# A change to a kernel

A Trainium2 kernel in raw Bass for eight cores. Each change is traced through the code before it is run; then its result is given, and at the end why.

## The inputs

From the reference program:

~~~python
kernel_name = 'mk_sandwich_d1_jaxref_1024_bd904d'
def setup_inputs(seed: int = 0):
    np.random.seed(seed)
    _w = jnp.asarray
    def _L0_attn_setup():
        import jax, jax.numpy as jnp
        import numpy as np
        B, N, E = (2, 2048, 1024)
        H, D = (16, 64)
        BASE = 10000.0
        EPS = 1e-05
        def _lrpe(x, offset=0):
            x = jax.nn.silu(x)
            b, n, h, d = x.shape
            inv_freq = BASE ** (-(jnp.arange(d // 2, dtype=jnp.float32) * 2.0) / d)
            pos = jnp.arange(n, dtype=jnp.float32) + offset
            ang = pos[:, None] * inv_freq[None, :]
            cos = jnp.cos(ang)[None, :, None, :].astype(x.dtype)
            sin = jnp.sin(ang)[None, :, None, :].astype(x.dtype)
            x1, x2 = (x[..., :d // 2], x[..., d // 2:])
            return jnp.concatenate([x1 * cos - x2 * sin, x1 * sin + x2 * cos], axis=-1)
        key = jax.random.key(seed)
        ks = jax.random.split(key, 8)
        std = 0.02
        return {'x': jax.random.normal(ks[0], (B, N, E), dtype=jnp.float32), 'Wq': jax.random.normal(ks[1], (E, E), dtype=jnp.float32) * std, 'Wk': jax.random.normal(ks[2], (E, E), dtype=jnp.float32) * std, 'Wv': jax.random.normal(ks[3], (E, E), dtype=jnp.float32) * std, 'Wo': jax.random.normal(ks[4], (E, E), dtype=jnp.float32) * std, 'Wg1': jax.random.normal(ks[5], (E, D), dtype=jnp.float32) * std, 'Wg2': jax.random.normal(ks[6], (D, E), dtype=jnp.float32) * std, 'gamma': jnp.ones((E,), dtype=jnp.float32), 'beta': jnp.zeros((E,), dtype=jnp.float32)}
    _L0_attn_in = _L0_attn_setup()
    def _L0_ffn_setup():
        import jax, jax.numpy as jnp
        import numpy as np
        B, F, D, H, E, K = (4, 2048, 1024, 2048, 8, 2)
        key = jax.random.key(seed)
        ks = jax.random.split(key, 9)
        sc = lambda k, shape, fan_in: jax.random.normal(k, shape, jnp.float32) * fan_in ** (-0.5)
        return {'x': jax.random.normal(ks[0], (B, F, D), jnp.float32), 'rw1': sc(ks[1], (D, D), D), 'rb1': jnp.zeros((D,), jnp.float32), 'rw2': sc(ks[2], (D, E), D), 'rb2': jnp.zeros((E,), jnp.float32), 'ew1': sc(ks[3], (E, D, H), D), 'eb1': jnp.zeros((E, H), jnp.float32), 'ew2': sc(ks[4], (E, H, D), H), 'eb2': jnp.zeros((E, D), jnp.float32)}
    _L0_ffn_in = _L0_ffn_setup()
    _d = {
        "L0_attn_x": _L0_attn_in["x"],
        "L0_attn_Wq": _L0_attn_in["Wq"],
        "L0_attn_Wk": _L0_attn_in["Wk"],
        "L0_attn_Wv": _L0_attn_in["Wv"],
        "L0_attn_Wo": _L0_attn_in["Wo"],
        "L0_attn_Wg1": _L0_attn_in["Wg1"],
        "L0_attn_Wg2": _L0_attn_in["Wg2"],
        "L0_attn_gamma": _L0_attn_in["gamma"],
        "L0_attn_beta": _L0_attn_in["beta"],
        "L0_ffn_rw1": _L0_ffn_in["rw1"],
        "L0_ffn_rb1": _L0_ffn_in["rb1"],
        "L0_ffn_rw2": _L0_ffn_in["rw2"],
        "L0_ffn_rb2": _L0_ffn_in["rb2"],
        "L0_ffn_ew1": _L0_ffn_in["ew1"],
        "L0_ffn_eb1": _L0_ffn_in["eb1"],
        "L0_ffn_ew2": _L0_ffn_in["ew2"],
        "L0_ffn_eb2": _L0_ffn_in["eb2"],
    }
    _x0 = _d["L0_attn_x"]
    _d["L0_attn_x"] = jax.random.normal(jax.random.fold_in(jax.random.key(seed), 1), (8, 4096, 1024), dtype=_x0.dtype)
    del _x0
    return _d
~~~

## The kernel

This version passes the check below. Parts that the changes do not touch are left out, as marked.

~~~python
import numpy as np
import ml_dtypes
from contextlib import ExitStack
import concourse.bass as bass
import concourse.mybir as mybir
from concourse.bass_utils import run_bass_kernel_spmd
F32 = mybir.dt.float32
BF16 = mybir.dt.bfloat16
U32 = mybir.dt.uint32
AF = mybir.ActivationFunctionType
ALU = mybir.AluOpType
AX = mybir.AxisListType
NB, NTOK, E = 8, 4096, 1024
H, D = 16, 64
C = 128
NCH = NTOK // C
KT = E // 128
NEXP, DH = 8, 2048
KT2 = DH // 128
EPS = 1e-5
RBASE = 10000.0
UNIT = 128
TB = 2 * UNIT
NPAIR, NSINGLE = 32, 7
NBLK = NPAIR + NSINGLE
NEVEN = 20
FIRST1 = 25
NCOL = 2 * NEVEN
NPAD = TB
NROW = NEXP * NTOK + NBLK * TB
NIT = NCH + 3
GROUPS = [(4 * g, 4) for g in range(7)] + [(28, 3), (31, 1)]
NG = len(GROUPS)
NX = 7
NT = 3
NL = 8
NY = 12
SKIP = 4096
# ... lines 39 to 51 left out
class Steps:
    def __init__(self, eng, sem):
        self.eng, self.sem, self.n = eng, sem, 0
    def done(self, inst):
        inst.then_inc(self.sem, 1)
        self.n += 1
    def wait(self):
        self.eng.wait_ge(self.sem, self.n)
def transpose_order():
    uses = [("ln", 0)]
    for i in range(NIT):
        for kind, c in (("t", i - 3), ("o", i - 2), ("ln", i + 1), ("q", i), ("k", i)):
            if 0 <= c < NCH and (kind, c) != ("ln", 0):
                uses.append((kind, c))
    return {use: n + 1 for n, use in enumerate(uses)}
def group_of(c):
    return next(g for g, (first, n) in enumerate(GROUPS) if first <= c < first + n)
def r1_tiles(i):
    if i < 6:
        return None, ()
    if i >= NCH:
        return 6 + i - NCH, range(4 if i == NCH else 0, KT)
    m = (i - 6) % 4 * 2
    return (i - 6) // 4, (m, m + 1)
def logits_group(i):
    if i > NCH:
        return 6 + i - NCH - 1
    return (i - 10) // 4 if i >= 10 and (i - 10) % 4 == 0 else None
def ranks_group(i):
    return (i - 11) // 4 if i >= 11 and (i - 11) % 4 == 0 and i < NCH else None
def ranks_late(i):
    return 6 + i - NCH - 1 if i > NCH else None
def count(n, buffers):
    return len(range(n, NCH, buffers))
def halves(b):
    return (1,) if b >= FIRST1 and b % 2 == 1 else (0, 1)
def upto(b):
    return sum(len(halves(n)) for n in range(b))
def nth(b, j):
    return upto(b) + halves(b).index(j) + 1
def pairs_upto(b):
    return sum(len(halves(n)) == 2 for n in range(b))
def user_of(b, j):
    return b - 1 if j in halves(b - 1) else b - 2
def sums_of(b, j):
    return j if len(halves(b)) == 2 else 0
def same_parity(b):
    return sum(len(halves(n)) for n in range(b % 2, b + 1, 2))
TR = transpose_order()
def build():
    nc = bass.Bass("TRN2", target_bir_lowering=False)
    dt = nc.dram_tensor
    x = dt("x", [NTOK, E], F32, kind="ExternalInput")
    Wq = dt("Wq", [E, E], F32, kind="ExternalInput")
    Wk = dt("Wk", [E, E], F32, kind="ExternalInput")
    Wv = dt("Wv", [E, E], F32, kind="ExternalInput")
    Wo = dt("Wo", [E, E], F32, kind="ExternalInput")
    Wg1 = dt("Wg1", [E, D], F32, kind="ExternalInput")
    Wg2 = dt("Wg2", [D, E], F32, kind="ExternalInput")
    gamma_fm = dt("gamma_fm", [128, KT], F32, kind="ExternalInput")
    beta_fm = dt("beta_fm", [128, KT], F32, kind="ExternalInput")
    rw1 = dt("rw1", [E, E], F32, kind="ExternalInput")
    rb1_fm = dt("rb1_fm", [128, KT], F32, kind="ExternalInput")
    rw2 = dt("rw2", [E, NEXP], F32, kind="ExternalInput")
    rb2_b = dt("rb2_b", [128, NEXP], F32, kind="ExternalInput")
    ew1 = dt("ew1", [NEXP * 128, KT * DH], F32, kind="ExternalInput")
    eb1_rows = dt("eb1_rows", [NEXP * 128, KT2], F32, kind="ExternalInput")
    ew2 = dt("ew2", [NEXP * 128, KT2 * E], F32, kind="ExternalInput")
    eb2 = dt("eb2", [NEXP, E], F32, kind="ExternalInput")
    cosr = dt("cosr", [C, NCH * 32], F32, kind="ExternalInput")
    sinr = dt("sinr", [C, NCH * 32], F32, kind="ExternalInput")
    triu_in = dt("triu", [C, C], F32, kind="ExternalInput")
    ltri_in = dt("ltri", [C, C], F32, kind="ExternalInput")
    ident_in = dt("ident", [C, C], F32, kind="ExternalInput")
    out = dt("out", [NTOK, E], F32, kind="ExternalOutput")
    x1s = dt("x1s", [NTOK, E], F32, kind="Internal")
    ts_ = dt("ts", [NTOK + NPAD, E], BF16, kind="Internal")
    ys = dt("ys", [NTOK + NPAD, E], F32, kind="Internal")
    slots = dt("slots", [NROW, 3], F32, kind="Internal")
    w1s = dt("w1s", [NEXP * 128, KT * DH], BF16, kind="Internal")
    w2s = dt("w2s", [NEXP * 128, KT2 * E], BF16, kind="Internal")
    with ExitStack() as ctx:
        def sb(name, shape, d):
            return ctx.enter_context(nc.sbuf_tensor(name, shape, d))
        def ps(name, shape, d):
            return ctx.enter_context(nc.psum_tensor(name, shape, d))
        def sem(name):
            return ctx.enter_context(nc.semaphore(name))
        half = KT * DH
        wA = sb("wA", [128, 2 * half], BF16)
        wB = sb("wB", [128, 2 * half], BF16)
        w1b = [wA[:, 0:half], wB[:, 0:half]]
        w2b = [wA[:, half:2 * half], wB[:, half:2 * half]]
        def square(w, n):
            return w[:, n * KT * E:(n + 1) * KT * E].rearrange("p (k n) -> p k n", k=KT)
# ... lines 147 to 154 left out
        def carver():
            taken = [0]
            def take(n, d=BF16):
                o, m = taken[0], n * (2 if d == F32 else 1)
                taken[0] = o + m
                v = scr[:, o:o + m]
                return v.bitcast(F32) if d == F32 else v
            return take
# ... lines 163 to 184 left out
        used = [0]
        def temp(n, d=F32):
            o = used[0]
            m = n if d == F32 else n // 2
            used[0] = o + m
            return room[:, o:o + m] if d == F32 else room[:, o:o + m].bitcast(d)
        cmp = temp(NEXP * 32, BF16).rearrange("p (x i) -> p x i", x=NEXP)
        nn = temp(2 * NEXP).rearrange("p (a x) -> p a x", a=2)
        Sn = temp(NEXP)
        cum = temp(2 * NEXP).rearrange("p (a x) -> p a x", a=2)
        wgt = temp(2 * NEXP).rearrange("p (a x) -> p a x", a=2)
        m1, qq = temp(1), temp(1)
        G = temp(2 * NCOL * 8, BF16).rearrange("p (a c x) -> p a c x", a=2, x=8)
        Gn = temp(2 * NCOL * 8, BF16).rearrange("p (a c x) -> p a c x", a=2, x=8)
        es = temp(2 * NCOL).rearrange("p (a c) -> p a c", a=2)
        ss = temp(2 * NCOL).rearrange("p (a c) -> p a c", a=2)
        isS, bey, ee, vv, tt, same, wf = [temp(NCOL) for _ in range(7)]
        fS = temp(8)
        take = carver()
        xg = [take(2 * E).rearrange("p (a n) -> p a n", a=2) for _ in range(2)]
        xT = [take(KT * TB).rearrange("p (k t) -> p k t", k=KT) for _ in range(2)]
        hT = take(KT2 * TB).rearrange("p (k t) -> p k t", k=KT2)
        yo = take(2 * E, F32).rearrange("p (a n) -> p a n", a=2)
        eb2b = [take(E, F32) for _ in range(2)]
        x1x = take(5 * E, F32).rearrange("p (a n) -> p a n", a=5)
        take = carver()
# ... lines 211 to 213 left out
        def x1_of(c):
            if c < 24:
                return x1h[c // 8][:, c % 8, :], c // 8
            return (x1x[:, c - 24, :], 3) if c < 29 else (x1l[:, c - 29, :], 4)
# ... lines 218 to 253 left out
        kk = sb("kk", [128, 2, NCOL], F32)
        rR = sb("rR", [128, NCOL], F32)
        oS = sb("oS", [128, 8], F32)
        pcol = sb("pcol", [128, 1], F32)
        ones8 = sb("ones8", [128, NEXP], F32)
        lidx = sb("lidx", [128, NCOL], U32)
        lidx1 = sb("lidx1", [128, 8], U32)
        eidx = sb("eidx", [128, NCOL], U32)
        bidx = sb("bidx", [128, NCOL], U32)
        widx = sb("widx", [128, NCOL], U32)
        lst = [sb(f"lst{i}", [128, 2, 3], F32) for i in range(NL)]
        eb1b = [sb(f"eb1b{i}", [128, KT2], F32) for i in range(4)]
        init = og[:, 0:768].rearrange("p (i c) -> p i c", c=3)
        zero = sb("zero", [128, E // 2], F32)
        zpad = rt
        pa = ps("pa", [128, 1024], F32)
        pb = ps("pb", [128, 1024], F32)
        pc = ps("pc", [128, 1024], F32)
        pT = ps("pT", [128, KT, C], BF16)
        pS = ps("pS", [128, 512], F32)
# ... lines 274 to 285 left out
        t_out = [sem(f"t_out{n}") for n in range(NT)]
        y_zero = sem("y_zero")
        cast0_out = [sem("cast0_out0"), sem("cast0_out1")]
        cast_out = sem("cast_out")
        list_out, pad_out = sem("list_out"), sem("pad_out")
# ... lines 291 to 317 left out
        w1_in = [sem("w1_in0"), sem("w1_in1")]
        w2_in = [sem("w2_in0"), sem("w2_in1")]
        w1_pre, w2_pre = sem("w1_pre"), sem("w2_pre")
# ... lines 321 to 329 left out
        def prog_sync(e):
# ... lines 331 to 349 left out
            e.dma_start(ts_[NTOK:NTOK + NPAD, :].rearrange("(p a) n -> p (a n)", a=2), zb
                        ).then_inc(pad_out, 16)
            for a in range(2):
                e.dma_start(ys[NTOK + a * 128:NTOK + (a + 1) * 128, :], zpad).then_inc(pad_out, 16)
            e.wait_ge(v_init, 3)
            e.wait_ge(wv_in, 16)
            for c in range(4, NX):
                e.dma_start(xb[c], x[c * C:(c + 1) * C, :]).then_inc(x_in[c], 16)
            for i in range(NIT):
                c = i - 3
                if c >= 0:
                    e.wait_ge(t_done, c + 1)
                    e.dma_start(ts_[c * C:(c + 1) * C, :], tb[c % NT]).then_inc(t_out[c % NT], 16)
                c = i - 2
                if 0 <= c < NCH:
# ... lines 365 to 375 left out
                if i == NCH:
                    e.wait_ge(cast0_out[0], 16)
                    e.wait_ge(k_mm, NCH)
                    e.dma_start(w1b[0], w1s[0:128, :]).then_inc(w1_pre, 16)
                if i == NIT - 1:
                    e.wait_ge(cast0_out[1], 16)
                    e.wait_ge(v_mm, NCH)
                    e.wait_ge(ao_mm, NCH)
                    e.dma_start(w2b[0], w2s[0:128, :]).then_inc(w2_pre, 16)
            for n in range(NX):
                e.wait_ge(x1_out[n], 16 * count(n, NX))
            x1v = x1s[:, :].rearrange("(c p) n -> p c n", p=C)
            e.wait_ge(h_mm, KT2 * (NBLK - 1))
            e.dma_start(x1x, x1v[:, 24:29, :]).then_inc(x1_in[3], 16)
            e.dma_start(x1h[0], x1v[:, 0:8, :]).then_inc(x1_in[0], 16)
            e.wait_ge(o_mm, upto(NBLK - 1))
            e.dma_start(x1h[1], x1v[:, 8:16, :]).then_inc(x1_in[1], 16)
            e.wait_ge(h_mm, KT2 * NBLK)
            e.dma_start(x1h[2], x1v[:, 16:24, :]).then_inc(x1_in[2], 16)
            e.wait_ge(y_add[0], 16 * NBLK)
# ... lines 396 to 403 left out
        def prog_gpsimd(e):
            def load(dst, src, signal):
                e.dma_start(dst, src[:, :].rearrange("(k p) n -> p k n", p=128)
                            ).then_inc(signal, 16)
            e.dma_start(identbf[:, :], ident_in[:, :]).then_inc(id_in, 16)
            load(Wq_bf, Wq, wq_in)
# ... lines 410 to 418 left out
            def rstd(kind, n, eps, nmr):
                e.wait_ge(mv_done[kind], n)
                step.done(e.tensor_scalar(ve[:, kind, 1:2], mv[:, kind, 1:2], eps, None, ALU.add))
                step.done(e.tensor_scalar(ve[:, kind, 0:1], mv[:, kind, 0:1], -1.0, None, ALU.mult))
                step.wait()
                step.done(e.tensor_tensor(rs[:, kind, 0:1], ve[:, kind, 1:2], mhalf[:, :], ALU.pow))
                step.wait()
                e.tensor_tensor(nmr, ve[:, kind, 0:1], rs[:, kind, 0:1], ALU.mult
                                ).then_inc(rs_done[kind], 1)
            step.done(e.memset(mhalf[:, :], -0.5))
            step.wait()
            rstd(X, 1, EPS, rs[:, X, 1:2])
            iu = init.bitcast(U32)
# ... lines 432 to 458 left out
            def scatter(c):
                g = group_of(c)
                if c == 0:
                    e.wait_ge(list_out, 32)
                    e.wait_ge(g_init, 17)
                if c == GROUPS[g][0]:
                    e.wait_ge(ridx_done, g + 1)
                    e.wait_ge(pay_done, g + 1)
                for k in range(2):
                    e.indirect_dma_start(
                        slots[:, :], bass.IndirectOffsetOnAxis(ridx[:, c, k:k + 1], 0),
                        pay[:, c, k, :], None).then_inc(slot_out, 16)
            for i in range(NIT):
                if i + 1 < NCH:
                    e.wait_ge(ln1_done, i + 1)
                    rstd(X, i + 2, EPS, rs[:, X, 1:2])
                if i % 2 == 0 and i < 4 * NEXP:
                    n = i // 4
                    rows = slice(n * 128, (n + 1) * 128)
                    signal = cast_out if n else cast0_out[i // 2 % 2]
                    if i % 4 == 0:
                        e.dma_start(w1s[rows, :], ew1[rows, :], max_dma_last_dim=8192
                                    ).then_inc(signal, 16)
                    else:
                        e.dma_start(w2s[rows, :], ew2[rows, :], max_dma_last_dim=8192
                                    ).then_inc(signal, 16)
                if 12 <= i < NCH:
                    scatter(i - 12)
                elif i in (NCH, NCH + 1):
                    for n in range(2):
                        scatter(20 + 2 * (i - NCH) + n)
                elif i == NIT - 1:
                    for c in range(24, 28):
                        scatter(c)
                c = i
# ... lines 494 to 520 left out
            for q in range(NCH // 2):
# ... lines 522 to 526 left out
                step.done(e.tensor_scalar(ve[:, k, 0], mv[:, k, 0], -1.0, None, ALU.mult))
                step.wait()
                step.done(e.tensor_tensor(rs[:, k, 0], ve[:, k, 1],
                                          mhalf[:, :].to_broadcast([128, 2]), ALU.pow))
                step.wait()
                step.done(e.tensor_tensor(ve[:, k, 0], ve[:, k, 0], rs[:, k, 0], ALU.mult))
                step.wait()
                e.tensor_tensor(rs[:, k, 1], ve[:, k, 0], nm3[:, 2 * q:2 * q + 2], ALU.add
                                ).then_inc(frs_done, 1)
        def blocks_gpsimd(e):
            last_row, last_token = e.to_reg(NEXP * 128 - 1), e.to_reg(NTOK + NPAD - 1)
            last_expert = e.to_reg(NEXP - 1)
            def list_in(b):
                if len(halves(b)) == 2:
                    e.indirect_dma_start(
                        lst[b % NL][:, :, :].rearrange("p a c -> p (a c)"), None,
                        slots[:, :].rearrange("(r a) c -> r (a c)", a=2),
                        bass.IndirectOffsetOnAxis(lidx[:, b:b + 1], 0)).then_inc(lst_in[b % NL], 16)
                else:
                    n = (b - FIRST1) // 2
                    e.indirect_dma_start(
                        lst[b % NL][:, 1, :], None, slots[:, :],
                        bass.IndirectOffsetOnAxis(lidx1[:, n:n + 1], 0)).then_inc(lst_in[b % NL], 16)
            def tokens_in(b):
                e.wait_ge(lst_in[b % NL], 16 * (b // NL + 1))
                ids = lst[b % NL][:, :, :].bitcast(U32)
                for j in halves(b):
                    e.indirect_dma_start(
                        xg[b % 2][:, j, :], None, ts_[:, :],
                        bass.IndirectOffsetOnAxis(ids[:, j, 0:1], 0)).then_inc(xg_in[b % 2], 16)
            def bias1_in(b):
                e.indirect_dma_start(
                    eb1b[b % 4][:, :], None, eb1_rows[:, :],
                    bass.IndirectOffsetOnAxis(eidx[:, b:b + 1], 0)).then_inc(eb1_in[b % 4], 16)
            def bias2_in(b):
                e.indirect_dma_start(
                    eb2b[b % 2], None, eb2[:, :],
                    bass.IndirectOffsetOnAxis(bidx[:, b:b + 1], 0),
                    bounds_check=last_expert, oob_is_err=False).then_inc(eb2_in[b % 2], 16)
            def weights_in(b, dst, table, signal):
                e.indirect_dma_start(
                    dst[b % 2], None, table[:, :],
                    bass.IndirectOffsetOnAxis(widx[:, b:b + 1], 0),
                    bounds_check=last_row, oob_is_err=False).then_inc(signal[b % 2], 16)
            e.wait_ge(table_done, 1)
            e.wait_ge(slot_out, 16 * 2 * NCH)
            for b in range(4):
                list_in(b)
            for b in range(2):
                bias1_in(b)
            e.wait_ge(pad_out, 48)
            for n in range(NT):
                e.wait_ge(t_out[n], 16 * count(n, NT))
            tokens_in(0)
            e.wait_ge(cast_out, 16 * 2 * (NEXP - 1))
            e.wait_ge(r1_mm, NG * KT)
            weights_in(1, w1b, w1s, w1_in)
            e.wait_ge(w1_pre, 16)
            weights_in(0, w1b, w1s, w1_in)
            tokens_in(1)
            e.wait_ge(w2_pre, 16)
            weights_in(0, w2b, w2s, w2_in)
            for n in range(NX):
                e.wait_ge(x1_out[n], 16 * count(n, NX))
            e.wait_ge(l_mm, NG)
            weights_in(1, w2b, w2s, w2_in)
            for b in range(2):
                bias2_in(b)
            e.wait_ge(y_zero, 16 * NCH)
            for b in range(NBLK):
                if b + 4 < NBLK:
                    list_in(b + 4)
                if b + 2 < NBLK:
                    if b >= 2:
                        e.wait_ge(h_ev, KT2 * (b - 1))
                    bias1_in(b + 2)
                    e.wait_ge(xt_mm, upto(b + 1))
                    e.wait_ge(base_done, upto(b + 1))
                    tokens_in(b + 2)
                    e.wait_ge(h_mm, KT2 * (b + 1))
                    weights_in(b + 2, w1b, w1s, w1_in)
                if b > 0:
                    e.wait_ge(y_add[0], 16 * b)
                    e.wait_ge(y_add[1], 16 * pairs_upto(b))
                ids = lst[b % NL][:, :, :].bitcast(U32)
                for j in halves(b):
                    n = sums_of(b, j)
                    e.wait_ge(o_ev, nth(b, j))
                    e.indirect_dma_start(
                        ys[:, :], bass.IndirectOffsetOnAxis(ids[:, j, 0:1], 0), yo[:, n, :], None,
                        bounds_check=last_token, compute_op=ALU.add).then_inc(y_add[n], 16)
                if b + 2 < NBLK:
                    weights_in(b + 2, w2b, w2s, w2_in)
                    bias2_in(b + 2)
        def prog_tensor(e):
            def transposes(src, kind, c):
                n = TR[(kind, c)]
                e.wait_ge(tr_ev, n - 1)
                for j in range(KT):
                    t = e.transpose(pT[:, j, :], src[:, j * 128:(j + 1) * 128], identbf[:, :])
                t.then_inc(tr_mm, 1)
            def project(dst, lhs, w, signal):
                for nh in range(2):
                    for k in range(KT):
                        m = e.matmul(dst[:, nh * 512:(nh + 1) * 512], lhs[:, k, :],
                                     w[:, k, nh * 512:(nh + 1) * 512],
                                     start=(k == 0), stop=(k == KT - 1))
                m.then_inc(signal, 1)
            def energies(c, a):
                for j in range(4):
                    tile = 4 * a + j
                    for par in range(2):
                        rows = slice(64 * par, 64 * par + 64)
                        col = par * 512 + j * 128
                        m = e.matmul(pa[:, col:col + 128], kT[rows, tile, :], qT[rows, tile, :],
                                     start=True, stop=True)
                m.then_inc(en_mm, 1)
# ... lines 644 to 804 left out
        def logits(e, g):
            e.wait_ge(l_ev, g)
            for s in range(GROUPS[g][1]):
                for k in range(KT):
                    mm = e.matmul(pl[:, s * NEXP:(s + 1) * NEXP], r1b[:, k, s * C:(s + 1) * C],
                                  rw2_bf[:, k, :], start=(k == 0), stop=(k == KT - 1))
            mm.then_inc(l_mm, 1)
        def ranks(e, g):
# ... lines 813 to 826 left out
            e.matmul(at, ones128[:, :], carry[:, :].unsqueeze(1).to_broadcast([128, n, NEXP]),
                     start=False, stop=True, skip_group_check=True).then_inc(rank_mm, 1)
        def blocks_tensor(e):
            e.wait_ge(x1_done, NCH)
            e.wait_ge(tr_ev, len(TR))
            e.wait_ge(sbf_done, 2 * NCH)
            for b in range(NBLK):
                if b == 0:
                    tokens_t(e, 0)
                    e.wait_ge(table_done, 1)
                if b == 0:
                    e.wait_ge(w1_pre, 16)
                e.wait_ge(w1_in[b % 2], 16 * (b // 2 + 1))
                e.wait_ge(xt_ev, upto(b + 1))
                if b > 0:
                    e.wait_ge(o_ev, nth(user_of(b, 0), 0))
                cols = slice(halves(b)[0] * C, TB)
                for m in range(KT2):
                    n = b * KT2 + m
                    if n >= 4:
                        e.wait_ge(h_ev, n - 3)
                    for k in range(KT):
                        mm = e.matmul(ph[m % 4][:, cols],
                                      w1b[b % 2][:, k * DH + m * 128:k * DH + (m + 1) * 128],
                                      xT[b % 2][:, k, cols], start=(k == 0), stop=(k == KT - 1))
                    mm.then_inc(h_mm, 1)
                if b + 1 < NBLK:
                    tokens_t(e, b + 1)
                if b == 0:
                    e.wait_ge(w2_pre, 16)
                e.wait_ge(w2_in[b % 2], 16 * (b // 2 + 1))
                e.wait_ge(h_ev, KT2 * (b + 1) - 2)
                for j in halves(b):
                    if b > 0 and j == 1:
                        e.wait_ge(o_ev, upto(b))
                    for nh in range(2):
                        for k in range(KT2):
                            if j == halves(b)[0] and nh == 0 and k == KT2 - 2:
                                e.wait_ge(h_ev, KT2 * (b + 1))
                            mm = e.matmul(po[j][:, nh * 512:(nh + 1) * 512],
                                          hT[:, k, j * C:(j + 1) * C],
# ... lines 868 to 870 left out
        def tokens_t(e, b):
            e.wait_ge(xg_in[b % 2], 16 * same_parity(b))
            for j in halves(b):
                if b > 0:
                    e.wait_ge(xt_ev, nth(user_of(b, j), j))
                for k in range(KT):
                    t = e.transpose(pt[j][:, k, :], xg[b % 2][:, j, k * 128:(k + 1) * 128],
                                    identbf[:, :])
                t.then_inc(xt_mm, 1)
        def prog_scalar(e):
            def norm(dst, src, kind, n, signal):
                e.wait_ge(rs_done[kind], n)
                e.activation(dst, src, AF.Identity, bias=rs[:, kind, 1:2], scale=rs[:, kind, 0:1]
                             ).then_inc(signal, 1)
            def evict_t(dst, kind, c):
                e.wait_ge(tr_mm, TR[(kind, c)])
                e.copy(dst, pT[:, :, :]).then_inc(tr_ev, 1)
            e.wait_ge(x_in[0], 16)
            norm(lnb, xb[0], X, 1, ln1_done)
            evict_t(ln1T, "ln", 0)
            tiles = 0
            for i in range(NIT):
                c = i - 3
                if c >= 0:
                    if c >= NT:
                        e.wait_ge(t_out[c % NT], 16 * (c // NT))
                        e.wait_ge(tr_mm, TR[("t", c - NT)])
                    norm(tb[c % NT], xb[c % NX], X1, c + 1, t_done)
                c = i - 2
# ... lines 900 to 988 left out
            for b in range(NBLK):
# ... lines 990 to 993 left out
                for m in range(KT2):
                    e.wait_ge(h_mm, b * KT2 + m + 1)
                    e.activation(hT[:, m, cols], ph[m % 4][:, cols], AF.Silu,
                                 bias=eb1b[b % 4][:, m:m + 1]).then_inc(h_ev, 1)
# ... lines 998 to 1009 left out
        def routed_s(e, g):
            e.wait_ge(dd_done, g + 1)
            e.wait_ge(pay_done, g)
            n = GROUPS[g][1]
            e.activation(dth[:, 0:n], dd[:, 0:n], AF.Tanh, scale=0.5).then_inc(dth_done, 1)
        def rope(e, step, src, rot, dst, c, signal):
            sv = src.rearrange("p (h a d) -> p h a d", h=H, a=2)
            rv = rot.rearrange("p (h a d) -> p h a d", h=H, a=2)
# ... lines 1018 to 1022 left out
            s32 = src.rearrange("p (g d) -> p g d", d=32)
            step.wait()
            step.done(e.tensor_tensor(
                s32, s32, cosb[:, c, :].unsqueeze(1).to_broadcast([128, 2 * H, 32]), ALU.mult))
            step.wait()
            for a, op in ((0, ALU.subtract), (1, ALU.add)):
                e.tensor_tensor(dv[:, :, a, :], sv[:, :, a, :], rv[:, :, a, :], op
                                ).then_inc(signal, 1)
        def prog_vector(e):
            step = Steps(e, v_step)
            def then(inst):
                step.done(inst)
                step.wait()
            def stats(src, kind, signal):
                for nh in range(2):
                    step.done(e.bn_stats(st[:, kind, nh, :], src[:, nh * 512:(nh + 1) * 512]))
                step.wait()
                e.bn_aggr(mv[:, kind, :], st[:, kind, :, :].rearrange("p a b -> p (a b)")
                          ).then_inc(signal, 1)
            def masks(c, a):
                e.wait_ge(en_mm, 2 * c + a + 1)
                for par in range(2):
                    e.tensor_tensor(eT[:, a, par, :, :],
                                    pa[:, par * 512:(par + 1) * 512].rearrange(
                                        "p (j t) -> p j t", j=4),
                                    trium[:, :].unsqueeze(1).to_broadcast([128, 4, C]), ALU.mult
                                    ).then_inc(mask_done, 1)
            def logits_ev(g):
                n = GROUPS[g][1]
                e.wait_ge(l_mm, g + 1)
                e.tensor_tensor(lsb[:, 0:n, :], pl[:, 0:n * NEXP].rearrange("p (s x) -> p s x", s=n),
                                rb2_sb[:, :].unsqueeze(1).to_broadcast([128, n, NEXP]), ALU.add
                                ).then_inc(l_ev, 1)
            def choices(g):
# ... lines 1057 to 1060 left out
                for s in range(n):
                    step.done(e.max(mx[:, s, :], lsb[:, s, :]))
                step.wait()
                for s in range(n):
                    step.done(e.max_index(ix[:, s, :], mx[:, s, :], lsb[:, s, :]))
                e.wait_ge(dth_done, g)
                e.tensor_tensor(dd[:, 0:n], mx[:, 0:n, 0], mx[:, 0:n, 1], ALU.subtract
                                ).then_inc(dd_done, 1)
                step.wait()
                then(e.tensor_copy(ixf[:, 0:n, :], ix[:, 0:n, 0:2]))
                for k in range(2):
# ... lines 1072 to 1074 left out
                if g > 0:
                    e.wait_ge(rank_mm, g)
                    step.done(e.tensor_tensor(carry[:, :], carry[:, :], Ms[:, :], ALU.add))
                step.wait()
                e.tensor_tensor(Mb[:, 0:n, :], oh[:, 0, 0:n, :], oh[:, 1, 0:n, :], ALU.add
                                ).then_inc(m_done, 1)
# ... lines 1081 to 1083 left out
            def ranks_ev(g):
                n = GROUPS[g][1]
                e.wait_ge(rank_mm, g + 1)
                e.tensor_tensor(tmp[:, 0:n, :], prk[:, 0:n * NEXP].rearrange("p (s x) -> p s x", s=n),
                                base8[:, 0:n, :], ALU.add).then_inc(rank_ev, 1)
            def places(g):
# ... lines 1090 to 1097 left out
                for k in range(2):
                    step.done(e.tensor_tensor(prod[:, k, 0:n, :], oh[:, k, 0:n, :], tmp[:, 0:n, :],
                                              ALU.mult))
                step.wait()
                for k in range(2):
                    step.done(e.reduce_sum(rf[:, 0:n, k], prod[:, k, 0:n, :], axis=AX.X))
                step.wait()
                e.tensor_copy(ridx[:, cs, :], rf[:, 0:n, :]).then_inc(ridx_done, 1)
            def block_table():
# ... lines 1107 to 1127 left out
                for a in range(2):
                    step.done(e.tensor_tensor(
                        G[:, a, :, 0:7], kk[:, a, :].unsqueeze(2).to_broadcast([128, NCOL, 7]),
                        cum[:, a, 0:7].unsqueeze(1).to_broadcast([128, NCOL, 7]), ALU.is_ge))
                step.wait()
                for a in range(2):
                    step.done(e.reduce_sum(es[:, a, :], G[:, a, :, 0:7], axis=AX.X))
                    step.done(e.tensor_tensor(
                        Gn[:, a, :, 0:7], G[:, a, :, 0:7],
                        wgt[:, a, 0:7].unsqueeze(1).to_broadcast([128, NCOL, 7]), ALU.mult))
                step.wait()
                for a in range(2):
                    step.done(e.reduce_sum(ss[:, a, :], Gn[:, a, :, 0:7], axis=AX.X))
                then(e.tensor_tensor(ee, es[:, 1, :], es[:, 0, :], ALU.subtract))
                step.done(e.tensor_tensor(ee, ee, isS, ALU.mult))
                step.done(e.tensor_tensor(vv, kk[:, 0, :], ss[:, 0, :], ALU.subtract))
                then(e.scalar_tensor_tensor(tt, ss[:, 1, :], nn[:, 1, 0:1], kk[:, 0, :], ALU.add,
                                            ALU.subtract))
                step.done(e.tensor_tensor(ee, ee, es[:, 0, :], ALU.add))
                then(e.tensor_tensor(tt, tt, ss[:, 0, :], ALU.add))
                one = lambda t: t.rearrange("p (i a) -> p a i", a=2)[:, 1, FIRST1 // 2:NEVEN]
                step.done(e.tensor_tensor(tt, tt, isS, ALU.mult))
                step.done(e.tensor_tensor(fS, one(bey), oS[:, :], ALU.subtract))
                step.done(e.tensor_scalar(wf, ee, 128.0, pcol[:, :], ALU.mult, ALU.add))
                step.done(e.tensor_scalar(same[:, 0:1], ee[:, 0:1], 0.0, None, ALU.is_equal))
                step.done(e.memset(same[:, 1:2], 0.0))
                then(e.tensor_tensor(same[:, 2:NCOL], ee[:, 2:NCOL], ee[:, 0:NCOL - 2],
                                     ALU.is_equal))
                step.done(e.tensor_tensor(vv, vv, tt, ALU.add))
                step.done(e.tensor_tensor(fS, fS, one(isS), ALU.mult))
                step.done(e.tensor_copy(eidx[:, :], wf))
                step.done(e.scalar_tensor_tensor(widx[:, :], same, float(SKIP), wf,
                                                 ALU.mult, ALU.add))
                step.done(e.tensor_copy(bidx[:, 0:2], ee[:, 0:2]))
                then(e.scalar_tensor_tensor(bidx[:, 2:NCOL], same[:, 2:NCOL], float(SKIP),
                                            ee[:, 2:NCOL], ALU.mult, ALU.add))
                step.done(e.tensor_tensor(fS, fS, oS[:, :], ALU.add))
                then(e.scalar_tensor_tensor(tt, ee, float(NTOK // TB), vv, ALU.mult, ALU.add))
                step.done(e.tensor_scalar(lidx[:, :], tt, float(TB // 2), pcol[:, :],
                                          ALU.mult, ALU.add))
                then(e.scalar_tensor_tensor(fS, one(tt), 2.0, fS, ALU.mult, ALU.add))
                step.done(e.tensor_scalar(lidx1[:, :], fS, float(UNIT), pcol[:, :],
                                          ALU.mult, ALU.add))
                step.wait()
                e.engine_nop().then_inc(table_done, 1)
            def tokens_ev(b):
                if b >= 2:
                    e.wait_ge(h_mm, KT2 * (b - 1))
                for j in halves(b):
                    e.wait_ge(xt_mm, nth(b, j))
                    e.tensor_copy(xT[b % 2][:, :, j * C:(j + 1) * C], pt[j]).then_inc(xt_ev, 1)
            def blocks():
                for b in range(NBLK):
# ... lines 1181 to 1184 left out
                    for j in halves(b):
# ... lines 1186 to 1188 left out
                        if b > 0:
                            e.wait_ge(y_add[sums_of(b, j)], 16 * (pairs_upto(b) if j and
                                                                  sums_of(b, j) else b))
                        then(e.tensor_scalar(sums, eb2b[b % 2], lst[b % NL][:, j, 1:2], None,
# ... lines 1193 to 1209 left out
            for i in range(NIT):
# ... lines 1211 to 1216 left out
                if c < NCH:
                    if c == 0:
                        e.wait_ge(tab_in, 32)
                        e.wait_ge(pad_out, 48)
                    e.wait_ge(q_silu, c + 1)
                    if c > 0:
# ... lines 1223 to 1280 left out
            e.wait_ge(rank_mm, NG)
            step.wait()
            e.tensor_tensor(carry[:, :], carry[:, :], Ms[:, :], ALU.add).then_inc(m_done, 1)
            block_table()
# ... lines 1285 to 1305 left out
_NC_CACHE = None
def _get_nc():
    global _NC_CACHE
    if _NC_CACHE is None:
        _NC_CACHE = build()
    return _NC_CACHE
def kernel(**inputs):
# ... lines 1313 to 1315 left out
    by_partition = lambda a: f32(a.reshape(NEXP, -1, 128, a.shape[2]).transpose(0, 2, 1, 3)
                                 .reshape(NEXP * 128, -1))
    base = {
        "Wq": g["L0_attn_Wq"], "Wk": g["L0_attn_Wk"], "Wv": g["L0_attn_Wv"],
        "Wo": g["L0_attn_Wo"], "Wg1": g["L0_attn_Wg1"], "Wg2": g["L0_attn_Wg2"],
        "gamma_fm": f32(g["L0_attn_gamma"].reshape(KT, 128).T),
        "beta_fm": f32(g["L0_attn_beta"].reshape(KT, 128).T),
        "rw1": g["L0_ffn_rw1"],
        "rb1_fm": f32(g["L0_ffn_rb1"].reshape(KT, 128).T),
        "rw2": g["L0_ffn_rw2"],
        "rb2_b": f32(np.broadcast_to(g["L0_ffn_rb2"], (128, NEXP))),
        "ew1": by_partition(g["L0_ffn_ew1"]),
        "eb1_rows": f32(g["L0_ffn_eb1"].reshape(NEXP, KT2, 128).transpose(0, 2, 1)
                        .reshape(NEXP * 128, KT2)),
        "ew2": by_partition(g["L0_ffn_ew2"]),
        "eb2": g["L0_ffn_eb2"],
        "cosr": cos_rep, "sinr": sin_rep, "triu": triu, "ident": ident,
        "ltri": np.triu(np.ones((C, C), dtype=np.float32), 1),
    }
    xfull = g["L0_attn_x"]
    in_maps = []
    for b in range(NB):
        m = dict(base)
        m["x"] = np.ascontiguousarray(xfull[b])
# ... lines 1340 to 1346 left out
~~~

## The check

Each version is built for the chip and then run in the instruction-level simulator with its race detector on. The run must end, and the outputs must be finite and agree with the reference within bounds. A version can fail by a data race, a semaphore race, a deadlock, NaN or inf, wrong values, a read of memory that it has not written, or a refusal by the build. The simulator fills memory that was never written with NaN and refuses most reads of bytes that still belong to an earlier tile.

## Change 1, to the kernel above

~~~diff
--- before.py
+++ after.py
@@ -26,6 +26,8 @@
 NEVEN = 20
 FIRST1 = 25
 NCOL = 2 * NEVEN
+NCAST = 6
+NF32 = NCOL
 NPAD = TB
 NROW = NEXP * NTOK + NBLK * TB
 NIT = NCH + 3
@@ -95,6 +97,8 @@
     return b - 1 if j in halves(b - 1) else b - 2
 def sums_of(b, j):
     return j if len(halves(b)) == 2 else 0
+def fetches(b):
+    return sum(3 if n < NF32 else 1 for n in range(b % 2, b + 1, 2))
 def same_parity(b):
     return sum(len(halves(n)) for n in range(b % 2, b + 1, 2))
 TR = transpose_order()
@@ -114,9 +118,9 @@
     rb1_fm = dt("rb1_fm", [128, KT], F32, kind="ExternalInput")
     rw2 = dt("rw2", [E, NEXP], F32, kind="ExternalInput")
     rb2_b = dt("rb2_b", [128, NEXP], F32, kind="ExternalInput")
-    ew1 = dt("ew1", [NEXP * 128, KT * DH], F32, kind="ExternalInput")
+    ew1 = dt("ew1", [NEXP * 128 * 2, KT * DH // 2], F32, kind="ExternalInput")
     eb1_rows = dt("eb1_rows", [NEXP * 128, KT2], F32, kind="ExternalInput")
-    ew2 = dt("ew2", [NEXP * 128, KT2 * E], F32, kind="ExternalInput")
+    ew2 = dt("ew2", [NEXP * 128 * 2, KT2 * E // 2], F32, kind="ExternalInput")
     eb2 = dt("eb2", [NEXP, E], F32, kind="ExternalInput")
     cosr = dt("cosr", [C, NCH * 32], F32, kind="ExternalInput")
     sinr = dt("sinr", [C, NCH * 32], F32, kind="ExternalInput")
@@ -198,7 +202,7 @@
         Gn = temp(2 * NCOL * 8, BF16).rearrange("p (a c x) -> p a c x", a=2, x=8)
         es = temp(2 * NCOL).rearrange("p (a c) -> p a c", a=2)
         ss = temp(2 * NCOL).rearrange("p (a c) -> p a c", a=2)
-        isS, bey, ee, vv, tt, same, wf = [temp(NCOL) for _ in range(7)]
+        isS, bey, ee, vv, tt, same, wf, raw, skip, wk = [temp(NCOL) for _ in range(10)]
         fS = temp(8)
         take = carver()
         xg = [take(2 * E).rearrange("p (a n) -> p a n", a=2) for _ in range(2)]
@@ -261,6 +265,7 @@
         eidx = sb("eidx", [128, NCOL], U32)
         bidx = sb("bidx", [128, NCOL], U32)
         widx = sb("widx", [128, NCOL], U32)
+        widx32 = sb("widx32", [128, 2, NF32], U32)
         lst = [sb(f"lst{i}", [128, 2, 3], F32) for i in range(NL)]
         eb1b = [sb(f"eb1b{i}", [128, KT2], F32) for i in range(4)]
         init = og[:, 0:768].rearrange("p (i c) -> p i c", c=3)
@@ -472,16 +477,13 @@
                 if i + 1 < NCH:
                     e.wait_ge(ln1_done, i + 1)
                     rstd(X, i + 2, EPS, rs[:, X, 1:2])
-                if i % 2 == 0 and i < 4 * NEXP:
-                    n = i // 4
-                    rows = slice(n * 128, (n + 1) * 128)
-                    signal = cast_out if n else cast0_out[i // 2 % 2]
-                    if i % 4 == 0:
-                        e.dma_start(w1s[rows, :], ew1[rows, :], max_dma_last_dim=8192
-                                    ).then_inc(signal, 16)
-                    else:
-                        e.dma_start(w2s[rows, :], ew2[rows, :], max_dma_last_dim=8192
-                                    ).then_inc(signal, 16)
+                for n in range(2 * NCAST):
+                    if n * NCH // (2 * NCAST) == i:
+                        rows = slice(n // 2 * 128, (n // 2 + 1) * 128)
+                        dst, src = ((w1s, ew1), (w2s, ew2))[n % 2]
+                        e.dma_start(dst[rows, :], src[:, :].rearrange("(r q) n -> r (q n)", q=2)[rows, :],
+                                    max_dma_last_dim=8192
+                                    ).then_inc(cast_out if n >= 2 else cast0_out[n], 16)
                 if 12 <= i < NCH:
                     scatter(i - 12)
                 elif i in (NCH, NCH + 1):
@@ -563,33 +565,42 @@
                     eb2b[b % 2], None, eb2[:, :],
                     bass.IndirectOffsetOnAxis(bidx[:, b:b + 1], 0),
                     bounds_check=last_expert, oob_is_err=False).then_inc(eb2_in[b % 2], 16)
-            def weights_in(b, dst, table, signal):
+            last_half = e.to_reg(NEXP * 128 * 2 - 1)
+            def weights_in(b, dst, table, source, signal):
                 e.indirect_dma_start(
                     dst[b % 2], None, table[:, :],
                     bass.IndirectOffsetOnAxis(widx[:, b:b + 1], 0),
                     bounds_check=last_row, oob_is_err=False).then_inc(signal[b % 2], 16)
+                if b < NF32:
+                    for q in range(2):
+                        e.indirect_dma_start(
+                            dst[b % 2][:, q * half // 2:(q + 1) * half // 2], None, source[:, :],
+                            bass.IndirectOffsetOnAxis(widx32[:, q, b:b + 1], 0),
+                            bounds_check=last_half, oob_is_err=False).then_inc(signal[b % 2], 16)
             e.wait_ge(table_done, 1)
             e.wait_ge(slot_out, 16 * 2 * NCH)
-            for b in range(4):
+            for b in range(2):
                 list_in(b)
+            for n in range(NT):
+                e.wait_ge(t_out[n], 16 * count(n, NT))
+            e.wait_ge(pad_out, 48)
+            tokens_in(0)
             for b in range(2):
                 bias1_in(b)
-            e.wait_ge(pad_out, 48)
-            for n in range(NT):
-                e.wait_ge(t_out[n], 16 * count(n, NT))
-            tokens_in(0)
-            e.wait_ge(cast_out, 16 * 2 * (NEXP - 1))
+            for b in range(2, 4):
+                list_in(b)
+            e.wait_ge(cast_out, 16 * (2 * NCAST - 2))
+            e.wait_ge(w1_pre, 16)
+            weights_in(0, w1b, w1s, ew1, w1_in)
             e.wait_ge(r1_mm, NG * KT)
-            weights_in(1, w1b, w1s, w1_in)
-            e.wait_ge(w1_pre, 16)
-            weights_in(0, w1b, w1s, w1_in)
+            weights_in(1, w1b, w1s, ew1, w1_in)
             tokens_in(1)
             e.wait_ge(w2_pre, 16)
-            weights_in(0, w2b, w2s, w2_in)
+            weights_in(0, w2b, w2s, ew2, w2_in)
             for n in range(NX):
                 e.wait_ge(x1_out[n], 16 * count(n, NX))
             e.wait_ge(l_mm, NG)
-            weights_in(1, w2b, w2s, w2_in)
+            weights_in(1, w2b, w2s, ew2, w2_in)
             for b in range(2):
                 bias2_in(b)
             e.wait_ge(y_zero, 16 * NCH)
@@ -604,7 +615,7 @@
                     e.wait_ge(base_done, upto(b + 1))
                     tokens_in(b + 2)
                     e.wait_ge(h_mm, KT2 * (b + 1))
-                    weights_in(b + 2, w1b, w1s, w1_in)
+                    weights_in(b + 2, w1b, w1s, ew1, w1_in)
                 if b > 0:
                     e.wait_ge(y_add[0], 16 * b)
                     e.wait_ge(y_add[1], 16 * pairs_upto(b))
@@ -616,7 +627,7 @@
                         ys[:, :], bass.IndirectOffsetOnAxis(ids[:, j, 0:1], 0), yo[:, n, :], None,
                         bounds_check=last_token, compute_op=ALU.add).then_inc(y_add[n], 16)
                 if b + 2 < NBLK:
-                    weights_in(b + 2, w2b, w2s, w2_in)
+                    weights_in(b + 2, w2b, w2s, ew2, w2_in)
                     bias2_in(b + 2)
         def prog_tensor(e):
             def transposes(src, kind, c):
@@ -836,7 +847,7 @@
                     e.wait_ge(table_done, 1)
                 if b == 0:
                     e.wait_ge(w1_pre, 16)
-                e.wait_ge(w1_in[b % 2], 16 * (b // 2 + 1))
+                e.wait_ge(w1_in[b % 2], 16 * fetches(b))
                 e.wait_ge(xt_ev, upto(b + 1))
                 if b > 0:
                     e.wait_ge(o_ev, nth(user_of(b, 0), 0))
@@ -854,7 +865,7 @@
                     tokens_t(e, b + 1)
                 if b == 0:
                     e.wait_ge(w2_pre, 16)
-                e.wait_ge(w2_in[b % 2], 16 * (b // 2 + 1))
+                e.wait_ge(w2_in[b % 2], 16 * fetches(b))
                 e.wait_ge(h_ev, KT2 * (b + 1) - 2)
                 for j in halves(b):
                     if b > 0 and j == 1:
@@ -1148,6 +1159,7 @@
                 one = lambda t: t.rearrange("p (i a) -> p a i", a=2)[:, 1, FIRST1 // 2:NEVEN]
                 step.done(e.tensor_tensor(tt, tt, isS, ALU.mult))
                 step.done(e.tensor_tensor(fS, one(bey), oS[:, :], ALU.subtract))
+                step.done(e.tensor_scalar(raw, ee, NCAST - 0.5, None, ALU.is_ge))
                 step.done(e.tensor_scalar(wf, ee, 128.0, pcol[:, :], ALU.mult, ALU.add))
                 step.done(e.tensor_scalar(same[:, 0:1], ee[:, 0:1], 0.0, None, ALU.is_equal))
                 step.done(e.memset(same[:, 1:2], 0.0))
@@ -1156,8 +1168,19 @@
                 step.done(e.tensor_tensor(vv, vv, tt, ALU.add))
                 step.done(e.tensor_tensor(fS, fS, one(isS), ALU.mult))
                 step.done(e.tensor_copy(eidx[:, :], wf))
-                step.done(e.scalar_tensor_tensor(widx[:, :], same, float(SKIP), wf,
+                step.done(e.tensor_copy(skip[:, 0:NCOL], same))
+                step.wait()
+                step.done(e.tensor_tensor(skip[:, 0:NF32], same[:, 0:NF32], raw[:, 0:NF32], ALU.max))
+                step.wait()
+                step.done(e.scalar_tensor_tensor(widx[:, :], skip, float(SKIP), wf,
                                                  ALU.mult, ALU.add))
+                then(e.tensor_tensor(skip[:, 0:NF32], same[:, 0:NF32], skip[:, 0:NF32],
+                                     ALU.subtract))
+                then(e.scalar_tensor_tensor(wk[:, 0:NF32], skip[:, 0:NF32], float(SKIP),
+                                            wf[:, 0:NF32], ALU.mult, ALU.add))
+                for q in range(2):
+                    step.done(e.tensor_scalar(widx32[:, q, :], wk[:, 0:NF32], 2.0,
+                                              2.0 * SKIP + q, ALU.mult, ALU.add))
                 step.done(e.tensor_copy(bidx[:, 0:2], ee[:, 0:2]))
                 then(e.scalar_tensor_tensor(bidx[:, 2:NCOL], same[:, 2:NCOL], float(SKIP),
                                             ee[:, 2:NCOL], ALU.mult, ALU.add))
@@ -1324,10 +1347,10 @@
         "rb1_fm": f32(g["L0_ffn_rb1"].reshape(KT, 128).T),
         "rw2": g["L0_ffn_rw2"],
         "rb2_b": f32(np.broadcast_to(g["L0_ffn_rb2"], (128, NEXP))),
-        "ew1": by_partition(g["L0_ffn_ew1"]),
+        "ew1": by_partition(g["L0_ffn_ew1"]).reshape(NEXP * 128 * 2, -1),
         "eb1_rows": f32(g["L0_ffn_eb1"].reshape(NEXP, KT2, 128).transpose(0, 2, 1)
                         .reshape(NEXP * 128, KT2)),
-        "ew2": by_partition(g["L0_ffn_ew2"]),
+        "ew2": by_partition(g["L0_ffn_ew2"]).reshape(NEXP * 128 * 2, -1),
         "eb2": g["L0_ffn_eb2"],
         "cosr": cos_rep, "sinr": sin_rep, "triu": triu, "ident": ident,
         "ltri": np.triu(np.ones((C, C), dtype=np.float32), 1),
~~~

### Trace

1. The diff, hunk by hunk.
- Constants `NCAST = 6`, `NF32 = NCOL` (40).
- `fetches(b)`: a count for `w1_in`/`w2_in` waits.
- `ew1`, `ew2` are declared `[2048, 8192]` instead of `[1024, 16384]`.
- Three more temps `raw, skip, wk` in `room`; new SBUF tensor `widx32` `[128, 2, 40]` U32.
- The cast loop covers 12 DMAs into `w1s`/`w2s`, with `cast0_out` and `cast_out`.
- `weights_in` gains two gathers from the float32 table, bounded by `last_half`.
- The prologue of `blocks_gpsimd` is reordered and its `cast_out` threshold changed.
- Later `weights_in` calls take the source table.
- The TensorE waits use `16 * fetches(b)`.
- `block_table` computes `raw`, `skip`, `widx`, `wk`, `widx32`.
- The host reshapes `ew1`, `ew2`.

2. Host layout. `by_partition` gives 1024 rows of 16384 elements. The row-major reshape to 2048 rows puts half q of row r at row 2r+q. In the kernel `half = KT * DH` = 16384, so `q * half // 2:(q + 1) * half // 2` is 0:8192 and 8192:16384. The gathered row of 8192 matches the destination width for both tables, since KT2*E is also 16384.

3. Cast loop. `n * NCH // (2 * NCAST) == i` gives n·32//12 = 0, 2, 5, 8, 10, 13, 16, 18, 21, 24, 26, 29 for n = 0..11. All are below NIT = 35, so every cast is issued once. n=0 signals `cast0_out[0]`, n=1 signals `cast0_out[1]`, both 16, which is what the sync queue waits for. n=2..11 are ten increments of 16 on `cast_out`, and the wait is `16 * (2 * NCAST - 2)` = 160, the full total. The view `"(r q) n -> r (q n)"` is contiguous, so the source rows are the old ones. Experts 6 and 7 stay unwritten in `w1s` and `w2s`.

4. Are rows 768..1023 of `w1s` read while unwritten? `raw` is `ee >= 5.5`, thus 1 for experts 6 and 7. `skip = max(same, raw)` and `widx = skip*4096 + wf`. With wf at most 7*128+127 = 1023, a raw column yields at least 4096, above `last_row` = 1023, so the gather drops it. For example, expert 6 at partition 0 gives 768+4096 = 4864. No unwritten row is fetched.

5. The float32 index. Afterwards `skip = same - skip`: same=0, raw=0 gives 0; same=0, raw=1 gives -1; same=1 gives 0 in either case. `wk = skip*4096 + wf`, then `widx32 = 2*wk + 8192 + q`. For expert 6, partition 5, not same: wf = 773, wk = -3323, and 2*wk+8192+q = 1546+q, which is row 2*773+q. Otherwise the result is 2*wf+8192+q, beyond 2047, and is dropped. All values are integers far below 2^24, so the VectorE float32 arithmetic is exact. The result is nonnegative before conversion to U32.

6. Block transitions. Block 0 has `same` = 1 when its expert is 0, and then the preload stays. If it is expert 7, bf16 is skipped and both halves come from float32. Column 1 has `same` = 0, so w1b[1] is filled either way. A middle block with b and b-2 of one expert skips all three and keeps the resident weights. The last block, b = 38, is below NF32, so its three DMAs are issued as well.

7. Vector ordering in `block_table`. `raw` reads `ee` after the `then(... tt ...)` that waited for the addition into `ee`. `tensor_copy(skip, same)` follows the `then` that finished `same`, and that `then` also covers `raw` and `wf`. A `step.wait()` stands before the max and another before `widx` reads `skip`. The next operation overwrites `skip` without waiting for the `widx` instruction: is that a hazard? It is a write after a read on one in-order engine; the Trainium skill says on VectorE that the next operation starts only once the earlier one's pipe is empty, warning about read-after-write visibility. The older read has therefore consumed its data. `wk` and `widx32` each follow a `then`. `widx32` is complete before `table_done`, since a `step.wait()` precedes the `engine_nop`.

8. Semaphore counts. Each block now contributes 48 to `w1_in[b % 2]`. `fetches(0)` = 3, wait 48; `fetches(2)` = 6, wait 96; `fetches(38)` = 60, wait 960. Can increments from block b+2 meet the wait of block b? `weights_in(b + 2, w1b, ...)` is issued after `e.wait_ge(h_mm, KT2 * (b + 1))`, which needs the TensorE to have passed block b's wait. For w2 the issue comes after `o_ev` of block b. Every threshold is the sum of all increments issued so far, so none can be met by a subset.

9. Do the three gathers race with each other on one destination? The bf16 gather names all of `dst[b % 2]`, and the float32 gathers its halves, with no wait between. The Trainium skill states that DMAs on one queue are not ordered, so safety must come from disjoint writes. By steps 4 and 5 the columns are exclusive: raw=0 drops both float32 gathers, raw=1 drops the bf16 one, and same drops all. Since `ee` is an expert per column, actual writes never overlap. What remains is whether the detector counts a dropped row by its static pattern. The printed code scatters 64 times into `slots[:, :]` with no wait between, and two halves add into `ys[:, :]` unordered, which suggests that indirect DRAM accesses are judged by real rows. For an SBUF gather destination this is not proven.

10. Cast in an indirect DMA. The destination is bf16 and the source float32. The Trainium skill allows a dtype cast on the SWDGE path only, and these DMAs are issued from GpSimd; it also lists indirect DMAs there. A float32 row of 8192 is 32 KiB, the same as the existing bf16 row of 16384 elements.

11. Prologue. `tokens_in(0)` still follows `table_done`, `slot_out`, all `t_out` and `pad_out`. Its `lst_in` comes from `list_in(0)`, issued before it. `list_in(2)` and `list_in(3)` moved behind it, yet precede their use. `weights_in(0, w1b, ...)` now precedes `r1_mm`, but follows `w1_pre`, whose own plain DMA already rewrote all of w1b[0] after `k_mm`. Destination 1 keeps its `r1_mm` wait. For w2, destination 0 follows `w2_pre`; destination 1 follows `x1_out` and `l_mm`, as before. Is there a cycle on `w1_pre`? It needs `cast0_out[0]` and `k_mm`, neither behind this point, and the GpSimd queue had already waited for the later `t_out`.

12. Space. `room` grows from 1274 to 1394 float32 words, and `widx32` adds 320 bytes. The size and neighbours of `room` are in left-out lines, so the total cannot be formed; growth is small. The left-out lines of `block_table` and `blocks_tensor` are not judged.

13. Weighing. Indices, thresholds and waits all agree in the printed lines. The riskiest new access is the pair of float32 gathers over the same weight buffer as the unordered bf16 gather; `2.0 * SKIP + q` together with `bounds_check=last_half` keeps their writes exclusive. The remaining doubts are a detector that counts dropped rows, and the unseen size of `room`. The forecast is a pass, with a data race as the next candidate.

Verdict before the run: it passes the check (chance of passing: 75 in 100).

### Result

The version failed with a data race.

~~~text
RaceCondition: Single-core race (core 0)
WRITE(wA) without proper synchronization with prior op WRITE(wA) that updates w1_in0 to 16, but this WRITE only waited on w1_in0 >= 0. Both are SDMA packets (numbered per (queue, engine) ring, over the whole run, in the order their producers registered them): prior is packets on SWDGE queue 0 (qPoolDynamic) engines 0,1,2,3,4,5,6,7,8,9,10,11,12,13,14,15 (#94 on engine 0); current is packets on SWDGE queue 0 (qPoolDynamic) engines 0,1,2,3,4,5,6,7,8,9,10,11,12,13,14,15 (#95 on engine 0): same ring (engine 0), but no packet from #94 up to (not including) #95 carries DMB or WB, and a bit on the lat [cut]
Prior Instruction I-1950 :  PL DMACopy out=[dt.bfloat16@wA_set:[[32768, 128], [1, 16384]]] in=[dt.bfloat16@w1s_set:[[16384, 1024], [1, 16384]], dt.uint32@widx_set:[[40, 128], [1, 1]], R[Pool_val_1023_1917]] queue=qPoolDynamic mode=Copy oob_is_err=False cce_op=AluOpType.bypass single_packet=False ant_dge_precooked=False  update:S[w1_in0]+=16
Current Instruction I-1951 :  PL DMACopy out=[dt.bfloat16@wA_set:[[32768, 128], [1, 8192]]] in=[dt.float32@ew1_set:[[8192, 2048], [1, 8192]], dt.uint32@widx32_set:[[80, 128], [1, 1]], R[Pool_val_2047_1923]] queue=qPoolDynamic mode=Copy oob_is_err=False cce_op=AluOpType.bypass single_packet=False ant_dge_precooked=False  update:S[w1_in0]+=16
~~~

## Trying a fix

Step 9 found this pair: I-1950, the `widx` gather over all of `w1b[0]`, and I-1951, the q=0 `widx32` gather, waited only on `w1_in0 >= 0`. Exclusive rows do not order them. A completion wait must separate them in every `weights_in` call; the message is cut.

~~~diff
--- before.py
+++ after.py
@@ -573,4 +573,5 @@
                     bounds_check=last_row, oob_is_err=False).then_inc(signal[b % 2], 16)
                 if b < NF32:
+                    e.wait_ge(signal[b % 2], 16 * (fetches(b) - 2))
                     for q in range(2):
                         e.indirect_dma_start(
~~~

For blocks 0 and 2 the new wait asks for 16 and 64, exactly all increments issued before the float32 pair, so the bf16 write has landed. That pair writes disjoint halves. The final totals stay 48 and 96, so the TensorE waits hold. Nothing the awaited DMA needs comes later on GpSimd, so no cycle appears. One function covers both tables. The remaining risk is a later fault, such as the reading of never-written scratch rows, which looks small. Chance of passing: 86 in 100.

The patched version passed the check.

The run confirms that a wait on each whole-buffer gather's full count clears the race and that no later fault stops the version; it was not run on a chip. The patch orders the reported pair for both tables in one function. It gives up an overlap: in each `weights_in` call GpSimd waits for the bf16 gather to land before it issues anything later, such as `tokens_in(1)` or the adds into `ys`.

## Why change 1 failed

The deciding rule is in the Trainium skill's DMA page: two DMAs on one queue of one engine are not ordered write after write, and the ordering that a kernel author has is the completion semaphore's full count. Before the change each `weights_in` call made one gather, so no such pair existed.

On a chip the written rows are exclusive by the index arithmetic, if `oob_is_err=False` drops the out-of-bounds rows. The objection is then likely the checker's alone, on declared destinations; the wait makes the order independent of that.

The trace in hindsight. Step 9 met the very pair and let it pass. It gave the rule that a queue does not order DMAs, then relied on "actual writes never overlap" and, though it called the point not proven, leaned on the detector subtracting dropped rows. Its support was weak. The scatters to `slots[:, :]` and the adds to `ys[:, :]` have indirect destinations in DRAM. The weight gathers have a fixed SBUF destination, and their indices choose only source rows. The destination is therefore declared in full, and the float32 gathers' halves lie inside it with no `wait_ge` between. That was visible before the run. Step 13 then ranked the doubt as a residue instead of the finding, and its statement that the waits all agree was false for this pair, which had no wait.

Step 7 closed the overwrite of `skip` too firmly: the Trainium skill's VectorE page adds that an instruction that is not held starts earlier, so the drain alone does not settle it. The check raised no objection to that pair in the patched version. The index arithmetic of steps 4 and 5 and the totals of step 8 hold, and the patched version's wait builds on those totals.

To carry over. When a change adds a DMA write whose declared SBUF destination overlaps that of another DMA write in flight, require that the first one be ordered complete before the second is issued, for example by a wait for its full count as here, even if out-of-bounds indices make the written rows exclusive. Gathers into disjoint parts of one buffer, such as the two float32 halves, need no wait between them. The detector here compared the declared destinations.
